# Layer-normalised linear recurrence with projection, then top-one routed expert gating

A Trainium2 kernel in raw Bass, and a series of changes to it. Each change is traced through the code, then its result is given.

In the first phase tokens pass in groups of 256: the sync engine loads `x_sb`, the vector engine takes statistics and scans the recurrence, the scalar engine normalises in place, the tensor engine transposes and multiplies, and the sync engine writes each result row with its mean and scale to the DRAM scratch `token_rows`. Alongside, Pool counts tokens per expert and scatters token ids into `slot_table`. In the second phase Pool gathers tiles of 128 tokens of one expert into the `RR` slots of `row_sb`; they are normalised, turned, multiplied by the expert's block, passed through SiLU, multiplied by the recurrence result, added to `x`, and scattered to the output. The operands of the projection, gate and expert products are split into a high and a low part. All ordering between engines and DMAs is by explicit semaphores whose waits count increments per group, tile or ring slot.

## The inputs

The reference program's inputs, by name, type and shape:

~~~text
L0_attn_inputs: float32 [4, 2048, 512]
L0_attn_A: float32 [512]
L0_attn_BC: float32 [512, 512]
L0_ffn_gate_w: float32 [8, 512]
L0_ffn_expert_w: float32 [8, 512, 512]
~~~

## The kernel

This version passes the check below. Parts that the changes do not touch are left out, as marked.

~~~python
from contextlib import ExitStack
import numpy as np
import concourse.bass as bass
from concourse import mybir
ALU = mybir.AluOpType
ACT = mybir.ActivationFunctionType
AX = mybir.AxisListType
F32 = mybir.dt.float32
F32R = mybir.dt.float32r
BF16 = mybir.dt.bfloat16
I32 = mybir.dt.int32
P = 128
EPS = 1e-5
def bass_recurrent_routed(nc, x_in, a_in, bc_in, gate_in, expert_in, out):
    BATCH, SEQ, D = x_in.shape
    E = gate_in.shape[0]
    O = bc_in.shape[1]
    TOKENS = BATCH * SEQ
    CH = D // P
    TPG = 2
    GT = TPG * P
    GROUPS = TOKENS // GT
    GPB = SEQ // GT
    BLOCKS = E * CH
    TILES = TOKENS // P + E - 1
    XR = 4
    WR = 2
    RR = 6
    OR = 3
    LOOPS = TILES // RR - 1
    ROW = D + O + 2
    TROWS = E * TOKENS // P + P
    LATE = 2
    LAST = (GROUPS - 1) % 2
    EMPTY = TOKENS
    assert D == O and BLOCKS == GROUPS and CH == 4 and WR == 2 and GPB % 4 == 0 and GROUPS % 4 == 0
    rows = nc.dram_tensor("token_rows", (TOKENS, O + 2), F32).ap()
    table = nc.dram_tensor("slot_table", (TROWS, P), I32).ap()
    table_flat = table.rearrange("r q -> (r q)").unsqueeze(1)
    x_flat = x_in.rearrange("b s d -> (b s) d")
    x_g = x_flat.rearrange("(g t p) d -> g p t d", p=P, t=TPG)
    rows_g = rows.rearrange("(g t p) d -> g p t d", p=P, t=TPG)
    out_flat = out.rearrange("b s d -> (b s) d")
    w_e = expert_in.rearrange("e (f p) c -> e f p c", p=P)
    with ExitStack() as ctx:
        def sb(name, shape, dt):
            return ctx.enter_context(nc.sbuf_tensor(name, shape, dt))
        def sem(name):
            return ctx.enter_context(nc.semaphore(name))
# ... lines 50 to 57 left out
        SIZES = {"x": XR * TPG * D, "hs": 2 * CH * GT, "s": 2 * TPG * (O + 2), "w": WR * D}
        work = sb("work", [P, sum(SIZES.values())], F32)
        at = dict(zip(SIZES, np.cumsum([0, *SIZES.values()]).tolist()))
        def part(start, *shape):
            flat = work[:, start:start + int(np.prod(shape))]
            names = "abcd"[:len(shape)]
            if len(shape) == 1:
                return flat
            return flat.rearrange(f"p ({' '.join(names)}) -> p {' '.join(names)}", **dict(zip(names, shape)))
        x_sb = part(at["x"], XR, TPG, D)
        hs = part(at["hs"], 2, CH, GT)
        s_out = part(at["s"], 2, TPG, O + 2)
        w_stage = part(at["w"], WR, D)
        hs_hi = [split[:, v, 0, :].rearrange("p (c n) -> p c n", c=CH) for v in range(2)]
# ... lines 72 to 74 left out
        bc_raw = part(at["s"], CH, O)
        empty_ids = part(at["x"] + (XR - 1) * TPG * D, TROWS).bitcast(I32)
        row_sb = part(0, RR, ROW)
        xn2 = part(RR * ROW, 2, D)
        o_sb = part(RR * ROW + 2 * D, OR, O)
        plan_at = RR * ROW + 2 * D + OR * O
        slot_tok = part(plan_at, TILES).bitcast(I32)
        assert plan_at >= at["w"] and plan_at + TILES <= sum(SIZES.values())
# ... lines 83 to 125 left out
        def bank(name, n=1):
            return ctx.enter_context(nc.psum_tensor(name, [P, n, 512], F32))
# ... lines 128 to 133 left out
        rank_ps = ps_gate[:, 0, 32:32 + TPG * E].rearrange("p (t e) -> p t e", t=TPG)
        gate_ps = ps_gate[:, 0, 64:64 + CH * E].rearrange("p (c e) -> p c e", c=CH)
        count_ps = ps_gate[:, 0, 96:96 + E]
        slot_ps = ps_gate[:, 0, 128:128 + P]
        part_ps = ps_gate[0:2 * E, 0, 256:256 + GT]
        w_ps = ps_w[:, 0, :]
        w_turned = w_ps.rearrange("p (k q) -> p k q", k=CH)
        x2_ps = [ps_xt[:, v, :] for v in range(2)]
        z_ps = [ps_s[:, v, :] for v in range(2)]
        g_ps = [ps_s[:, 2 + v, :] for v in range(2)]
        x_loaded = [sem(f"x_loaded{v}") for v in range(XR)]
        x_first = sem("x_first")
        s_stored = [sem(f"s_stored{v}") for v in range(2)]
        a_loaded = sem("a_loaded")
        bc_loaded = sem("bc_loaded")
        gate_loaded = sem("gate_loaded")
        w_loaded = [sem(f"w_loaded{v}") for v in range(WR)]
        table_empty = sem("table_empty")
        id_stored = [sem(f"id_stored{u}") for u in range(4)]
        blk_loaded = sem("blk_loaded")
        row_loaded = [sem(f"row_loaded{u}") for u in range(RR)]
        out_stored = [sem(f"out_stored{u}") for u in range(OR)]
        const_ready = sem("const_ready")
        empty_ready = sem("empty_ready")
        bc_hi_done = sem("bc_hi_done")
        bc_last_hi = sem("bc_last_hi")
        bc_lo_done = sem("bc_lo_done")
        root_loaded = sem("root_loaded")
        silu_loaded = sem("silu_loaded")
        gate_turned = sem("gate_turned")
        gate_hi_done = sem("gate_hi_done")
        gate_ready = sem("gate_ready")
        stats_done = sem("stats_done")
        dev_step = sem("dev_step")
        var_ready = sem("var_ready")
        std_ready = sem("std_ready")
# ... lines 170 to 200 left out
        slot_turned = sem("slot_turned")
        slot_tok_ready = sem("slot_tok_ready")
        tok_in_ready = sem("tok_in_ready")
        tok_out_ready = sem("tok_out_ready")
# ... lines 205 to 212 left out
        block = ctx.enter_context(nc.Block())
        def rounds(U, it, c, ring):
            return (U // ring) * it + c // ring
        def wait(engine, semaphore, count):
            if not (isinstance(count, int) and count <= 0):
                engine.wait_ge(semaphore, count)
        def block_of(whole, e, c):
            f = c % CH
            return whole[:, bass.ds(CH * (e + c // CH), CH), f * P:(f + 1) * P]
        @block.sync
        def _(sp):
            def load_x(it, c):
                nc.sync.dma_start(x_sb[:, c % XR], x_g[4 * it + c]).then_inc(x_loaded[c % XR], 16)
            def next_x(it, c):
                sp.wait_ge(xt_done, 4 * it + c + 1)
                load_x(it, c + XR)
            def store_s(it, c):
                sp.wait_ge(s_taken, TPG * (4 * it + c + 1))
                sp.wait_ge(mv_taken, 4 * it + c + 1)
                nc.sync.dma_start(rows_g[4 * it + c], s_out[:, c % 2]).then_inc(s_stored[c % 2], 16)
            def load_w(it, c):
                wait(sp, wt_done, 4 * it + c - WR + 1)
                nc.sync.dma_start(w_stage[:, c % WR], w_e[it + c // CH, c % CH]).then_inc(w_loaded[c % WR], 16)
            nc.sync.dma_start(x_sb[:, 0, 0], x_g[0][:, 0]).then_inc(x_first, 16)
            nc.sync.dma_start(x_sb[:, 0, 1:], x_g[0][:, 1:]).then_inc(x_loaded[0], 16)
            nc.sync.dma_start(gate_raw, gate_in).then_inc(gate_loaded, 16)
            with nc.allow_non_contiguous_dma(reason="512 decay factors, once"):
                nc.sync.dma_start(a_col[:, :], a_in.rearrange("(c p) -> p c", p=P)).then_inc(a_loaded, 16)
            load_x(0, 1)
            nc.sync.dma_start(bc_raw, bc_in.rearrange("(c p) o -> p c o", p=P)).then_inc(bc_loaded, 16)
            load_x(0, 2)
            for c in range(WR):
                load_w(0, c)
            sp.wait_ge(empty_ready, 1)
            nc.sync.dma_start(table.rearrange("(p r) q -> p (r q)", p=P), empty_ids).then_inc(table_empty, 16)
            sp.wait_ge(table_empty, 16)
            load_x(0, XR - 1)
            with sp.Fori(0, GROUPS // 4 - 1) as it:
                for c in range(4):
                    next_x(it, c)
                    load_w(it, c + WR)
                    store_s(it, c)
            for c in range(GROUPS - 4, GROUPS):
                if c + WR < BLOCKS:
                    load_w(0, c + WR)
                if c < GROUPS - 1:
                    store_s(0, c)
            sp.wait_ge(mv_taken, GROUPS)
            for t in range(TPG):
                sp.wait_ge(s_taken, TPG * (GROUPS - 1) + t + 1)
                nc.sync.dma_start(rows_g[GROUPS - 1][:, t], s_out[:, LAST, t]).then_inc(s_stored[LAST], 16)
        @block.gpsimd
        def _(pool):
            nc.gpsimd.memset(empty_ids, EMPTY).then_inc(empty_ready, 1)
            nc.gpsimd.memset(ident[:, :], 0.0).then_inc(const_ready, 1)
            nc.gpsimd.memset(before[:, :], 1.0).then_inc(const_ready, 1)
            nc.gpsimd.memset(ones[:, :], 1.0).then_inc(const_ready, 1)
            nc.gpsimd.memset(ones_f[:, :], 1.0).then_inc(const_ready, 1)
            nc.gpsimd.memset(id_step[:, :], 4 * GT).then_inc(const_ready, 1)
            nc.gpsimd.memset(eps_col[:, :], 4 * EPS).then_inc(const_ready, 1)
            nc.gpsimd.memset(seen[:, 0], 0.0).then_inc(const_ready, 1)
            nc.gpsimd.iota(prio[:, :, :], [[0, TPG], [-1, E]], base=E, channel_multiplier=0,
                           allow_small_or_imprecise_dtypes=True).then_inc(const_ready, 1)
            nc.gpsimd.iota(e_base[:, :, :], [[0, TPG], [TOKENS // P, E]], base=0, channel_multiplier=0,
                           allow_small_or_imprecise_dtypes=True).then_inc(const_ready, 1)
            nc.gpsimd.iota(j_col[:, :], [[0, 1]], base=0, channel_multiplier=1,
                           allow_small_or_imprecise_dtypes=True).then_inc(const_ready, 1)
            nc.gpsimd.iota(j_row[:, :], [[1, TILES]], base=0, channel_multiplier=0,
                           allow_small_or_imprecise_dtypes=True).then_inc(const_ready, 1)
            nc.gpsimd.iota(token_id[:, :, :], [[GT, 4], [P, TPG]], base=-4 * GT,
                           channel_multiplier=1).then_inc(const_ready, 1)
            pool.wait_ge(const_ready, 12)
            nc.gpsimd.affine_select(out=ident[:, :], in_=ident[:, :], compare_op=ALU.not_equal, fill=1.0,
                                    base=0, pattern=[[-1, P]], channel_multiplier=1).then_inc(const_ready, 1)
            nc.gpsimd.affine_select(out=before[:, :], in_=before[:, :], compare_op=ALU.is_gt, fill=0.0,
                                    base=0, pattern=[[1, P]], channel_multiplier=-1).then_inc(const_ready, 1)
            pool.wait_ge(const_ready, 14)
            def add_identity(it, c):
                w = w_stage[:, c % WR, (c % CH) * P:(c % CH + 1) * P]
                pool.wait_ge(w_loaded[c % WR], 16 * (rounds(4, it, c, WR) + 1))
                nc.gpsimd.tensor_tensor(w, w, ident[:, :], ALU.add).then_inc(w_ready, 1)
            def count(it, c):
                pool.wait_ge(onehot_ready, 4 * it + c + 1)
                wait(pool, rank_done, 4 * it + c)
                wait(pool, seen_ready, 4 * it + c)
                nc.gpsimd.tensor_tensor(seen[:, (c + 1) % 2], seen[:, c % 2], onehot[:, c % 2],
                                        ALU.add).then_inc(seen_ready, 1)
            def low_part(it, c):
                pool.wait_ge(hi_done, 4 * it + c + 1)
                wait(pool, s_done, TPG * (4 * it + c - 1))
                nc.gpsimd.tensor_tensor(hs_lo[c % 2], hs[:, c % 2], hs_hi[c % 2],
                                        ALU.subtract).then_inc(lo_done, 1)
            def next_ids(it, c):
                u = c % 4
                wait(pool, id_stored[u], 32 * rounds(4, it, c, 4))
                nc.gpsimd.tensor_tensor(token_id[:, u], token_id[:, u], id_step[:, :], ALU.add).then_inc(id_ready, 1)
            def scatter_ids(it, c):
                u = c % 4
                pool.wait_ge(table_empty, 16)
                pool.wait_ge(id_ready, 4 * it + c + 1)
                pool.wait_ge(slot_ready, 4 * it + c + 1)
                for t in range(TPG):
                    nc.gpsimd.indirect_dma_start(
                        out=table_flat, out_offset=bass.IndirectOffsetOnAxis(ap=slot_id[:, u, t:t + 1], axis=0),
                        in_=token_id[:, u, t:t + 1], in_offset=None,
                        bounds_check=E * TOKENS - 1, oob_is_err=False).then_inc(id_stored[u], 16)
            pool.wait_ge(bc_loaded, 16)
            nc.gpsimd.tensor_copy(bc_hi[:, CH - 1], bc_raw[:, CH - 1]).then_inc(bc_last_hi, 1)
            pool.wait_ge(bc_last_hi, 1)
            nc.gpsimd.tensor_tensor(bc_lo[:, CH - 1], bc_raw[:, CH - 1], bc_hi[:, CH - 1],
                                    ALU.subtract).then_inc(bc_lo_done, 1)
            add_identity(0, 0)
# ... lines 325 to 327 left out
            def group(it, c, left=2):
                count(it, c)
                if left >= 1:
                    low_part(it, c + 1)
                    next_ids(it, c + 1)
                scatter_ids(it, c)
                if left >= 2:
                    add_identity(it, c + 2)
            for c in range(4):
                group(0, c)
            with pool.Fori(1, GROUPS // 4 - 1) as it:
                for c in range(4):
                    group(it, c)
            for c in range(GROUPS - 4, GROUPS):
                group(0, c, left=GROUPS - 1 - c)
            for u in range(4):
                pool.wait_ge(id_stored[u], 32 * (GROUPS // 4))
            pool.wait_ge(blk_row_ready, 1)
            nc.gpsimd.indirect_dma_start(
                out=blk_i, out_offset=None, in_=table,
                in_offset=bass.IndirectOffsetOnAxis(ap=blk_row[:, 0:1], axis=0),
                bounds_check=TROWS - 1, oob_is_err=False).then_inc(blk_loaded, 16)
            def gather(it, c):
                u = c % RR
                n = RR * it + c
                if not isinstance(it, int):
                    pool.to_reg(n - RR + 1)
                pool.wait_ge(slot_tok_ready, 1)
                if isinstance(it, int) and n < RR:
                    tok = slot_tok[:, n:n + 1]
                else:
                    pool.wait_ge(tok_in_ready, n - RR + 1)
                    pool.wait_ge(o_ready, n - RR + 1)
                    tok = tok_in[:, u]
                nc.gpsimd.indirect_dma_start(
                    out=row_sb[:, u, 0:D], out_offset=None, in_=x_flat,
                    in_offset=bass.IndirectOffsetOnAxis(ap=tok, axis=0),
                    bounds_check=TOKENS - 1, oob_is_err=False).then_inc(row_loaded[u], 16)
                nc.gpsimd.indirect_dma_start(
                    out=row_sb[:, u, D:ROW], out_offset=None, in_=rows,
                    in_offset=bass.IndirectOffsetOnAxis(ap=tok, axis=0),
                    bounds_check=TOKENS - 1, oob_is_err=False).then_inc(row_loaded[u], 16)
            def scatter(it, c):
                u = c % OR
                n = RR * it + c
                if not isinstance(it, int):
                    pool.to_reg(n + 1)
                pool.wait_ge(slot_tok_ready, 1)
                pool.wait_ge(tok_out_ready, n + 1)
                pool.wait_ge(o_ready, n + 1)
                nc.gpsimd.indirect_dma_start(
                    out=out_flat, out_offset=bass.IndirectOffsetOnAxis(ap=tok_out[:, u], axis=0),
                    in_=o_sb[:, u], in_offset=None,
                    bounds_check=TOKENS - 1, oob_is_err=False).then_inc(out_stored[u], 16)
            for v in range(2):
                pool.wait_ge(s_stored[v], 16 * (GROUPS // 2 + (TPG - 1 if v == LAST else 0)))
            for c in range(RR):
                gather(0, c)
            with pool.Fori(0, LOOPS) as it:
                for c in range(RR):
                    scatter(it, c)
# ... lines 389 to 392 left out
                    gather(0, c + RR)
            for u in range(OR):
                pool.wait_ge(out_stored[u], 16 * len(range(u, TILES, OR)))
        @block.scalar
        def _(act):
            def root(it, c):
                act.wait_ge(var_ready, 4 * it + c + 1)
                wait(act, shift_ready, 4 * it + c)
                nc.scalar.activation(std2[:, :], mv[:, c % 4, :, 1], ACT.Sqrt, bias=eps_col[:, 0:1],
                                     scale=4.0).then_inc(std_ready, 1)
            def normalise(it, c, t):
                if t == 0:
                    act.wait_ge(shift_ready, 4 * it + c + 1)
                xt = x_sb[:, c % XR, t]
                nc.scalar.activation(xt, xt, ACT.Identity, bias=shift[:, c % 2, t:t + 1],
                                     scale=mv[:, c % 4, t, 1:2]).then_inc(xn_ready, 1)
            def copy_tail(it, c):
                act.wait_ge(xt_done, 4 * it + c + 1)
                wait(act, part_done, 4 * it + c)
                nc.scalar.copy(xnt_hi[:, CH // 2:], xt_ps[:, CH // 2:]).then_inc(xnt_tail, 1)
            def copy_head(it, c):
                act.wait_ge(scan_done, CH * (4 * it + c) + CH // 2)
                nc.scalar.copy(xnt_hi[:, :CH // 2], xt_ps[:, :CH // 2]).then_inc(xnt_head, 1)
            def copy_parts(it, c):
                act.wait_ge(part_done, 4 * it + c + 1)
                wait(act, score_done, 4 * it + c)
                nc.scalar.copy(score_sb[:, :], part_ps).then_inc(part_copied, 1)
            def high_part(it, c):
                act.wait_ge(scan_done, CH * (4 * it + c + 1))
                wait(act, s_done, TPG * (4 * it + c - 1))
                nc.scalar.copy(hs_hi[c % 2], hs[:, c % 2]).then_inc(hi_done, 1)
            def block_high(it, c):
                act.wait_ge(wt_done, 4 * it + c + 1)
                nc.scalar.copy(block_of(w_hi, it, c), w_turned).then_inc(w_hi_done, 1)
            def take_s(it, c):
                v = c % 2
                wait(act, s_stored[v], 16 * rounds(4, it, c, 2))
                nc.scalar.copy(s_out[:, v, :, O:O + 2], mv[:, c % 4]).then_inc(mv_taken, 1)
                for t in range(TPG):
                    act.wait_ge(s_done, TPG * (4 * it + c) + t + 1)
                    nc.scalar.copy(s_out[:, v, t, 0:O], ps_s[:, 2 * v + t, :]).then_inc(s_taken, 1)
            act.wait_ge(const_ready, 14)
            nc.scalar.activation(warm[:, :], eps_col[:, 0:1], ACT.Sqrt).then_inc(root_loaded, 1)
            root(0, 0)
            act.wait_ge(gate_turned, 1)
            nc.scalar.copy(gate_hl[:, :, 0:E], gate_ps).then_inc(gate_hi_done, 1)
            normalise(0, 0, 0)
            normalise(0, 0, 1)
            root(0, 1)
            copy_tail(0, 0)
            copy_head(0, 0)
            act.wait_ge(bc_loaded, 16)
            nc.scalar.copy(bc_hi[:, :CH - 1], bc_raw[:, :CH - 1]).then_inc(bc_hi_done, 1)
            high_part(0, 0)
            copy_parts(0, 0)
            normalise(0, 1, 0)
            normalise(0, 1, 1)
            def group(it, c, left=3, start=False):
                if left >= LATE:
                    block_high(it, c)
# ... lines 453 to 470 left out
            for c in range(4):
                group(0, c, start=(c == 0))
            with act.Fori(1, GROUPS // 4 - 1) as it:
                for c in range(4):
                    group(it, c)
# ... lines 476 to 478 left out
            for c in range(GROUPS - LATE, GROUPS):
                block_high(0, c)
            act.wait_ge(root_loaded, 1)
            nc.scalar.activation(warm[:, :], eps_col[:, 0:1], ACT.Silu).then_inc(silu_loaded, 1)
            def high_x2(it, c):
                act.wait_ge(x2_done, RR * it + c + 1)
                wait(act, z_done, RR * it + c - 1)
                nc.scalar.copy(x2_hi[c % 2], x2_ps[c % 2]).then_inc(x2_hi_done, 1)
            def silu(it, c):
                act.wait_ge(z_done, RR * it + c + 1)
                wait(act, prod_done, RR * it + c - 1)
                nc.scalar.activation(g_ps[c % 2], z_ps[c % 2], ACT.Silu).then_inc(silu_done, 1)
            def ids_in(it, c):
                wait(act, row_loaded[c % RR], 32 * rounds(RR, it, c, RR))
                nc.scalar.copy(tok_in[:, c % RR], slot_tok[:, bass.ds(RR * it + c, 1)]).then_inc(tok_in_ready, 1)
            def ids_out(it, c):
                wait(act, out_stored[c % OR], 16 * rounds(RR, it, c, OR))
                nc.scalar.copy(tok_out[:, c % OR], slot_tok[:, bass.ds(RR * it + c, 1)]).then_inc(tok_out_ready, 1)
            def tile(it, c, ahead=True):
                silu(it, c)
                high_x2(it, c + 2)
                ids_out(it, c)
                if ahead:
                    ids_in(it, c + RR)
            act.wait_ge(slot_tok_ready, 1)
            high_x2(0, 0)
            high_x2(0, 1)
            for c in range(RR):
                tile(0, c)
            with act.Fori(1, LOOPS) as it:
                for c in range(RR):
                    tile(it, c)
# ... lines 511 to 516 left out
        def _(dve):
            U = GPB
            def statistics(it, c, start=False):
                if start:
                    dve.wait_ge(x_first, 16)
                else:
                    dve.wait_ge(x_loaded[c % XR], 16 * (rounds(U, it, c, XR) + 1))
                for t in range(TPG):
                    if start and t == 1:
                        dve.wait_ge(x_loaded[0], 16)
                    last = nc.vector.bn_stats(stats[:, t, :], x_sb[:, c % XR, t])
                last.then_inc(stats_done, 1)
            def variance(it, c):
                for t in range(TPG):
                    last = nc.vector.bn_aggr(mv[:, c % 4, t], stats[:, t, :])
                last.then_inc(var_ready, 1)
            def scan(it, c):
                n = U * it + c
                v = c % 2
                dve.wait_ge(xt_done, n + 1)
                wait(dve, lo_done, n - 1)
                wait(dve, scan_done, CH * n)
                for k in range(CH):
                    if k == CH // 2:
                        dve.wait_ge(xnt_tail, n + 1)
                    start = 0.0 if c % GPB == 0 else hs[:, 1 - v, k, GT - 1:GT]
                    nc.vector.tensor_tensor_scan(hs[:, v, k, :], a_col[:, k:k + 1].to_broadcast([P, GT]),
                                                 xt_ps[:, k, :], start, ALU.mult, ALU.add).then_inc(scan_done, 1)
# ... lines 545 to 566 left out
            def low_xnt(it, c):
                n = U * it + c
                dve.wait_ge(xnt_head, n + 1)
                wait(dve, part_done, n)
                nc.vector.tensor_tensor(xnt_lo, xt_ps, xnt_hi, ALU.subtract).then_inc(xnt_lo_done, 1)
            def place(it, c, step):
                n = U * it + c
                u = c % 4
                if step == 0:
                    dve.wait_ge(rank_done, n + 1)
                    nc.vector.tensor_tensor(placed[:, :, :], rank_ps, onehot[:, c % 2], ALU.mult).then_inc(gate_step, 1)
                else:
                    dve.wait_ge(gate_step, 5 * n + 5)
                    wait(dve, id_stored[u], 32 * rounds(U, it, c, 4))
                    with nc.allow_low_precision(reason="one whole number below 2**24 and zeros: the sum is exact"):
                        nc.vector.tensor_reduce(slot_id[:, u], placed[:, :, :], AX.X, ALU.add).then_inc(slot_ready, 1)
            def route(it, c, ahead, behind=True):
# ... lines 584 to 614 left out
                for t in range(TPG):
                    last = nc.vector.tensor_scalar(onehot[:, v, t], ranked[:, t], first[:, t:t + 1], None,
                                                   ALU.is_equal)
                last.then_inc(onehot_ready, 1)
            def block_low(it, c):
                n = U * it + c
                dve.wait_ge(w_hi_done, n + 1)
                nc.vector.tensor_tensor(block_of(w_lo, U // CH * it, c), w_turned, block_of(w_hi, U // CH * it, c),
                                        ALU.subtract).then_inc(w_lo_done, 1)
            for c in range(2):
                statistics(0, c, start=(c == 0))
                dve.wait_ge(stats_done, c + 1)
                variance(0, c)
                for step in range(5):
                    deviation(0, c, step)
                if c == 0:
                    dve.wait_ge(gate_hi_done, 1)
                    nc.vector.tensor_tensor(gate_hl[:, :, E:2 * E], gate_ps, gate_hl[:, :, 0:E],
                                            ALU.subtract).then_inc(gate_ready, 1)
            dve.wait_ge(const_ready, 14)
            dve.wait_ge(a_loaded, 16)
            scan(0, 0)
            low_xnt(0, 0)
            dve.wait_ge(bc_hi_done, 1)
            nc.vector.tensor_tensor(bc_lo[:, :CH - 1], bc_raw[:, :CH - 1], bc_hi[:, :CH - 1],
                                    ALU.subtract).then_inc(bc_lo_done, 1)
            route(0, 0, False, behind=False)
            def group(it, c, left=3, start=False):
                if left >= 1:
                    scan(it, c + 1)
                    low_xnt(it, c + 1)
                if start:
# ... lines 647 to 672 left out
            def step(ins, k):
                ins.then_inc(plan_step, 1)
                dve.wait_ge(plan_step, k)
            dve.wait_ge(count_done, 1)
            step(nc.vector.tensor_scalar(tile_i[:, 0], count_ps, float(P - 1), None, ALU.add), 1)
            step(nc.vector.tensor_scalar(tile_i[:, 1], tile_i[:, 0], P.bit_length() - 1, None,
                                         ALU.logical_shift_right), 2)
            step(nc.vector.tensor_copy(tile_f[:, :], tile_i[:, 1]), 3)
            step(nc.vector.tensor_tensor_scan(tile_cum[:, :], ones_f[:, :], tile_f[:, :], 0.0, ALU.mult, ALU.add), 4)
            step(nc.vector.tensor_scalar(done[:, :], tile_cum[:, :], j_col[:, 0:1], None, ALU.is_le), 5)
            nc.vector.tensor_reduce(pick[:, 0:1], done[:, :], AX.X, ALU.add)
            step(nc.vector.tensor_tensor(done_n[:, :], done[:, :], tile_f[:, :], ALU.mult), 6)
            step(nc.vector.tensor_reduce(pick[:, 1:2], done_n[:, :], AX.X, ALU.add), 7)
            step(nc.vector.tensor_scalar(pick[:, 2:3], pick[:, 0:1], float(TOKENS // P), j_col[:, 0:1],
                                         ALU.mult, ALU.add), 8)
            nc.vector.tensor_tensor(blk_row[:, :], pick[:, 2:3], pick[:, 1:2], ALU.subtract).then_inc(blk_row_ready, 1)
            step(nc.vector.tensor_tensor(
                past, tile_cum[0:1, :].unsqueeze(1).to_broadcast([1, TILES, E]),
                j_row[0:1, :].unsqueeze(2).to_broadcast([1, TILES, E]), ALU.is_le), 9)
            step(nc.vector.tensor_reduce(e_row_f[:, :], past, AX.X, ALU.add), 10)
            nc.vector.tensor_scalar(e_row[:, :], e_row_f[:, :], float(E - 1), None, ALU.min).then_inc(e_row_ready, 1)
            for c in range(GROUPS - LATE, GROUPS - 1):
                block_low(0, c)
            dve.wait_ge(blk_loaded, 16)
            nc.vector.tensor_copy(blk_f, blk_i).then_inc(blk_f_ready, 1)
            dve.wait_ge(slot_turned, 1)
            nc.vector.tensor_copy(slot_tok[:, :], slot_ps[:, 0:TILES]).then_inc(slot_tok_ready, 1)
            block_low(0, GROUPS - 1)
            def normalise(it, c):
                row = row_sb[:, c % RR]
                dve.wait_ge(row_loaded[c % RR], 32 * (rounds(RR, it, c, RR) + 1))
                wait(dve, x2_done, RR * it + c - 1)
                nc.vector.tensor_scalar(xn2[:, c % 2], row[:, 0:D], row[:, D + O:D + O + 1], row[:, D + O + 1:ROW],
                                        ALU.subtract, ALU.mult).then_inc(xn2_ready, 1)
            def low_x2(it, c):
                dve.wait_ge(x2_hi_done, RR * it + c + 1)
                nc.vector.tensor_tensor(x2_lo[c % 2], x2_ps[c % 2], x2_hi[c % 2],
                                        ALU.subtract).then_inc(x2_lo_done, 1)
            def product(it, c):
                dve.wait_ge(silu_done, RR * it + c + 1)
                wait(dve, out_stored[c % OR], 16 * rounds(RR, it, c, OR))
                nc.vector.tensor_tensor(o_sb[:, c % OR], row_sb[:, c % RR, D:D + O], g_ps[c % 2],
                                        ALU.mult).then_inc(prod_done, 1)
            def residual(it, c):
                dve.wait_ge(prod_done, RR * it + c + 1)
                nc.vector.tensor_tensor(o_sb[:, c % OR], o_sb[:, c % OR], row_sb[:, c % RR, 0:D],
                                        ALU.add).then_inc(o_ready, 1)
            def tile(it, c, ahead=3):
                if ahead >= 3:
                    normalise(it, c + 3)
                if ahead >= 2:
                    low_x2(it, c + 2)
                product(it, c)
                residual(it, c)
# ... lines 727 to 739 left out
        def _(pe):
            pe.wait_ge(const_ready, 14)
            def turn_x(it, c):
                wait(pe, scan_done, CH * (4 * it + c))
                wait(pe, xnt_lo_done, 4 * it + c)
                for t in range(TPG):
                    pe.wait_ge(xn_ready, TPG * (4 * it + c) + t + 1)
                    for k in range(CH):
                        last = nc.tensor.transpose(xt_ps[:, k, t * P:(t + 1) * P],
                                                   x_sb[:, c % XR, t, k * P:(k + 1) * P], ident[:, :])
                last.then_inc(xt_done, 1)
            def score_parts(it, c):
                pe.wait_ge(xnt_lo_done, 4 * it + c + 1)
                wait(pe, slot_ready, 4 * it + c - 1)
                wait(pe, onehot_ready, 4 * it + c)
                for k in range(CH):
                    nc.tensor.matmul(part_ps, gate_hl[:, k], xnt_hi[:, k], start=(k == 0), stop=False)
                    last = nc.tensor.matmul(part_ps, gate_hl[:, k], xnt_lo[:, k], start=False, stop=(k == CH - 1))
                last.then_inc(part_done, 1)
            def scores(it, c):
                for t in range(TPG):
                    last = nc.tensor.transpose(score_ps[:, t], score_sb[:, t * P:(t + 1) * P],
                                               ident[0:2 * E, 0:2 * E])
                last.then_inc(score_done, 1)
            def ranks(it, c, more=True):
# ... lines 765 to 767 left out
                if more:
                    pe.wait_ge(part_copied, 4 * it + c + 2)
                nc.tensor.matmul(rank_ps, ones[:, :], e_base[:, :, :], start=True, stop=False)
                for i in range(TPG):
                    nc.tensor.matmul(rank_ps, ones[:, :], seen[:, c % 2, i].unsqueeze(1).to_broadcast([P, TPG, E]),
# ... lines 773 to 778 left out
            def turn_w(it, c):
                pe.wait_ge(w_ready, 4 * it + c + 1)
                wait(pe, w_lo_done, 4 * it + c)
                for k in range(CH):
                    last = nc.tensor.transpose(w_ps[:, k * P:(k + 1) * P],
                                               w_stage[:, c % WR, k * P:(k + 1) * P], ident[:, :])
                last.then_inc(wt_done, 1)
            def product_hi(it, c, t):
                v = c % 2
                if t == 0:
                    pe.wait_ge(hi_done, 4 * it + c + 1)
                    wait(pe, s_taken, TPG * (4 * it + c - 1))
                for k in range(CH):
                    left = hs_hi[v][:, k, t * P:(t + 1) * P]
                    nc.tensor.matmul(ps_s[:, 2 * v + t], left, bc_hi[:, k], start=(k == 0), stop=False)
                    nc.tensor.matmul(ps_s[:, 2 * v + t], left, bc_lo[:, k], start=False, stop=False)
            def product_lo(it, c, t):
                v = c % 2
                pe.wait_ge(lo_done, 4 * it + c + 1)
                for k in range(CH):
                    last = nc.tensor.matmul(ps_s[:, 2 * v + t], hs_lo[v][:, k, t * P:(t + 1) * P], bc_hi[:, k],
                                            start=False, stop=(k == CH - 1))
                last.then_inc(s_done, 1)
            def keep_warm(idle_bank, times):
                for _ in range(times):
                    nc.tensor.transpose(idle_bank[:, 0:P], ident[:, :], ident[:, :])
# ... lines 805 to 818 left out
            pe.wait_ge(bc_lo_done, 2)
            def group(it, c, turned=False, weights=True):
                if not turned:
                    turn_x(it, c + 1)
                product_hi(it, c, 0)
                product_hi(it, c, 1)
                score_parts(it, c + 1)
                product_lo(it, c, 0)
                ranks(it, c)
                scores(it, c + 1)
                product_lo(it, c, 1)
                if weights:
                    turn_w(it, c + 1)
# ... lines 832 to 855 left out
            def turn_x2(it, c):
                v = c % 2
                pe.wait_ge(xn2_ready, RR * it + c + 1)
                wait(pe, x2_lo_done, RR * it + c - 1)
                for k in range(CH):
                    last = nc.tensor.transpose(x2_ps[v][:, k * P:(k + 1) * P], xn2[:, v, k * P:(k + 1) * P],
                                               ident[:, :])
                last.then_inc(x2_done, 1)
            def expert(it, c, e):
                v = c % 2
                pe.wait_ge(x2_lo_done, RR * it + c + 1)
                wait(pe, silu_done, RR * it + c - 1)
                for k in range(CH):
                    hi, lo = x2_hi[v][:, k * P:(k + 1) * P], x2_lo[v][:, k * P:(k + 1) * P]
                    wh, wl = w_hi[:, e * CH + k], w_lo[:, e * CH + k]
                    nc.tensor.matmul(z_ps[v], hi, wh, start=(k == 0), stop=False)
                    nc.tensor.matmul(z_ps[v], hi, wl, start=False, stop=False)
                    last = nc.tensor.matmul(z_ps[v], lo, wh, start=False, stop=(k == CH - 1))
                last.then_inc(z_done, 1)
            def tile(it, c, ahead=True):
                e = nc.tensor.value_load(e_row[0:1, bass.ds(RR * it + c, 1)], min_val=0, max_val=E - 1)
                if ahead:
                    turn_x2(it, c + 1)
                expert(it, c, e)
# ... lines 880 to 889 left out
_INS = ["L0_attn_inputs", "L0_attn_A", "L0_attn_BC", "L0_ffn_gate_w", "L0_ffn_expert_w"]
def kernel(**inputs):
# ... lines 892 to 897 left out
    for name in _INS:
        a = _np.ascontiguousarray(inputs[name])
        arrays[f"in_{name}_dram"] = a
        args.append(nc.dram_tensor(f"in_{name}_dram", a.shape, _mybir.dt.from_np(a.dtype), kind="ExternalInput").ap())
    shape = inputs["L0_attn_inputs"].shape
    out = nc.dram_tensor("out_0_dram", shape, _mybir.dt.float32, kind="ExternalOutput").ap()
# ... lines 904 to 907 left out
~~~

## The check

Each version is built for the chip and then run in the instruction-level simulator with its race detector on. The run must end, and the outputs must be finite and agree with the reference within bounds. A version can fail by a data race (a PSUM bank conflict among them), a semaphore race, a deadlock, NaN or inf, wrong values, a read of memory that it has not written, or a refusal by the build. The simulator fills memory that was never written with NaN and refuses most reads of bytes that still belong to an earlier tile.

## Change 1, to the kernel above

~~~diff
--- before.py
+++ after.py
@@ -34,7 +34,7 @@
     LAST = (GROUPS - 1) % 2
     EMPTY = TOKENS
     assert D == O and BLOCKS == GROUPS and CH == 4 and WR == 2 and GPB % 4 == 0 and GROUPS % 4 == 0
-    rows = nc.dram_tensor("token_rows", (TOKENS, O + 2), F32).ap()
+    rows = nc.dram_tensor("token_rows", (TOKENS, ROW), F32).ap()
     table = nc.dram_tensor("slot_table", (TROWS, P), I32).ap()
     table_flat = table.rearrange("r q -> (r q)").unsqueeze(1)
     x_flat = x_in.rearrange("b s d -> (b s) d")
@@ -229,7 +229,7 @@
             def store_s(it, c):
                 sp.wait_ge(s_taken, TPG * (4 * it + c + 1))
                 sp.wait_ge(mv_taken, 4 * it + c + 1)
-                nc.sync.dma_start(rows_g[4 * it + c], s_out[:, c % 2]).then_inc(s_stored[c % 2], 16)
+                nc.sync.dma_start(rows_g[4 * it + c][:, :, D:ROW], s_out[:, c % 2]).then_inc(s_stored[c % 2], 16)
             def load_w(it, c):
                 wait(sp, wt_done, 4 * it + c - WR + 1)
                 nc.sync.dma_start(w_stage[:, c % WR], w_e[it + c // CH, c % CH]).then_inc(w_loaded[c % WR], 16)
@@ -260,7 +260,7 @@
             sp.wait_ge(mv_taken, GROUPS)
             for t in range(TPG):
                 sp.wait_ge(s_taken, TPG * (GROUPS - 1) + t + 1)
-                nc.sync.dma_start(rows_g[GROUPS - 1][:, t], s_out[:, LAST, t]).then_inc(s_stored[LAST], 16)
+                nc.sync.dma_start(rows_g[GROUPS - 1][:, t, D:ROW], s_out[:, LAST, t]).then_inc(s_stored[LAST], 16)
         @block.gpsimd
         def _(pool):
             nc.gpsimd.memset(empty_ids, EMPTY).then_inc(empty_ready, 1)
@@ -489,7 +489,7 @@
                 wait(act, prod_done, RR * it + c - 1)
                 nc.scalar.activation(g_ps[c % 2], z_ps[c % 2], ACT.Silu).then_inc(silu_done, 1)
             def ids_in(it, c):
-                wait(act, row_loaded[c % RR], 32 * rounds(RR, it, c, RR))
+                wait(act, row_loaded[c % RR], 16 * rounds(RR, it, c, RR))
                 nc.scalar.copy(tok_in[:, c % RR], slot_tok[:, bass.ds(RR * it + c, 1)]).then_inc(tok_in_ready, 1)
             def ids_out(it, c):
                 wait(act, out_stored[c % OR], 16 * rounds(RR, it, c, OR))
@@ -700,7 +700,7 @@
             block_low(0, GROUPS - 1)
             def normalise(it, c):
                 row = row_sb[:, c % RR]
-                dve.wait_ge(row_loaded[c % RR], 32 * (rounds(RR, it, c, RR) + 1))
+                dve.wait_ge(row_loaded[c % RR], 16 * (rounds(RR, it, c, RR) + 1))
                 wait(dve, x2_done, RR * it + c - 1)
                 nc.vector.tensor_scalar(xn2[:, c % 2], row[:, 0:D], row[:, D + O:D + O + 1], row[:, D + O + 1:ROW],
                                         ALU.subtract, ALU.mult).then_inc(xn2_ready, 1)
~~~

The change widens `token_rows` to `ROW` columns, stores `s_out` into columns `D:ROW`, and lowers the `row_loaded` waits in `ids_in` and `normalise` from 32 to 16 per round. Two things are to be checked: whether the `rows` gather delivers columns `D:ROW` of each token to `row_sb[:, u, D:ROW]`, and whether 16 per round on `row_loaded` covers every DMA that `gather` issues on it.

`CH == 4` with `P = 128` makes `D == O == 512`, so `ROW` is 1026. Both stores that the sync block makes through `rows_g` now target `D:ROW`, which leaves columns 0 to 511 of each token unwritten. The second DMA of `gather` reads `in_=rows` with an offset on axis 0 only, so `tok` picks a row and the transfer starts at its column 0. The destination `row_sb[:, u, D:ROW]` takes 514 elements per partition, which are columns 0 to 513 of the row. Of these, 512 were never written and hold NaN; only two come from `s_out`. The gather therefore does not deliver columns `D:ROW`, and it moves NaN out of `token_rows`.

`gather` issues two DMAs with `.then_inc(row_loaded[u], 16)`, 32 per round, while `normalise` waits for 16, so either DMA can satisfy it. This second fault needs both increments. The `rows` DMA reads its unwritten source before it posts its own increment, so the NaN is met first.

Verdict: it produces NaN or inf.

Result: the version produced NaN or inf.

~~~text
NonfiniteError: token_rows has 65536 nan elements, 99.61089494163424% of the runs that the gather moves
~~~

## Change 2, to the kernel above

~~~diff
--- before.py
+++ after.py
@@ -431,7 +431,7 @@
                 for t in range(TPG):
                     act.wait_ge(s_done, TPG * (4 * it + c) + t + 1)
                     nc.scalar.copy(s_out[:, v, t, 0:O], ps_s[:, 2 * v + t, :]).then_inc(s_taken, 1)
-            act.wait_ge(const_ready, 14)
+            act.wait_ge(const_ready, 13)
             nc.scalar.activation(warm[:, :], eps_col[:, 0:1], ACT.Sqrt).then_inc(root_loaded, 1)
             root(0, 0)
             act.wait_ge(gate_turned, 1)
@@ -489,7 +489,7 @@
                 wait(act, prod_done, RR * it + c - 1)
                 nc.scalar.activation(g_ps[c % 2], z_ps[c % 2], ACT.Silu).then_inc(silu_done, 1)
             def ids_in(it, c):
-                wait(act, row_loaded[c % RR], 32 * rounds(RR, it, c, RR))
+                wait(act, row_loaded[c % RR], 16 * rounds(RR, it, c, RR))
                 nc.scalar.copy(tok_in[:, c % RR], slot_tok[:, bass.ds(RR * it + c, 1)]).then_inc(tok_in_ready, 1)
             def ids_out(it, c):
                 wait(act, out_stored[c % OR], 16 * rounds(RR, it, c, OR))
@@ -631,7 +631,7 @@
                     dve.wait_ge(gate_hi_done, 1)
                     nc.vector.tensor_tensor(gate_hl[:, :, E:2 * E], gate_ps, gate_hl[:, :, 0:E],
                                             ALU.subtract).then_inc(gate_ready, 1)
-            dve.wait_ge(const_ready, 14)
+            dve.wait_ge(const_ready, 13)
             dve.wait_ge(a_loaded, 16)
             scan(0, 0)
             low_xnt(0, 0)
~~~

The change lowers the `const_ready` waits ahead of the scalar engine's `warm` activation and the vector engine's `scan(0, 0)` from 14 to 13, and the `row_loaded` wait in `ids_in` from 32 to 16 per round. Two things are to be checked: whether 13 on `const_ready` covers every constant those engines read, and whether both gathers reading `tok_in` have finished before `ids_in` rewrites it.

Twelve memsets and iotas raise `const_ready` to 12, and `pool.wait_ge(const_ready, 12)` stands before both `affine_select` calls. The Trainium skill (GPSIMD Engine Reference) has each Pool core finish its share of one instruction before the next, so 13 means the twelve and `ident`; only `before` can be open. `warm` and `root(0, 0)` read `eps_col`, one of the twelve. `scan(0, 0)` and, on the scalar engine, `copy_tail(0, 0)` wait for `xt_done`. `turn_x` raises that behind `pe.wait_ge(const_ready, 14)`, so everything either engine reads afterwards follows both selects.

`gather` adds 32 to `row_loaded[u]` per round. `ids_in(it, c + RR)` runs in `tile` after `silu(it, c)`, which waits for `z_done` of tile `RR * it + c`. That count follows `x2_lo_done`, `x2_hi_done`, `x2_done` and `xn2_ready`. The vector `normalise` raises `xn2_ready` only after `32 * (rounds(RR, it, c, RR) + 1)`. Both gathers have landed before `tok_in[:, c % RR]` is rewritten, and the lower wait meets a count already complete.

Verdict: it passes the check.

Result: the version passed the check.

## Change 3, to the kernel above

~~~diff
--- before.py
+++ after.py
@@ -34,7 +34,7 @@
     LAST = (GROUPS - 1) % 2
     EMPTY = TOKENS
     assert D == O and BLOCKS == GROUPS and CH == 4 and WR == 2 and GPB % 4 == 0 and GROUPS % 4 == 0
-    rows = nc.dram_tensor("token_rows", (TOKENS, O + 2), F32).ap()
+    rows = nc.dram_tensor("token_rows", (TOKENS, ROW), F32).ap()
     table = nc.dram_tensor("slot_table", (TROWS, P), I32).ap()
     table_flat = table.rearrange("r q -> (r q)").unsqueeze(1)
     x_flat = x_in.rearrange("b s d -> (b s) d")
@@ -143,6 +143,7 @@
         g_ps = [ps_s[:, 2 + v, :] for v in range(2)]
         x_loaded = [sem(f"x_loaded{v}") for v in range(XR)]
         x_first = sem("x_first")
+        x_copied = sem("x_copied")
         s_stored = [sem(f"s_stored{v}") for v in range(2)]
         a_loaded = sem("a_loaded")
         bc_loaded = sem("bc_loaded")
@@ -226,10 +227,12 @@
             def next_x(it, c):
                 sp.wait_ge(xt_done, 4 * it + c + 1)
                 load_x(it, c + XR)
+            def copy_x(it, c):
+                nc.sync.dma_start(rows_g[4 * it + c][:, :, 0:D], x_g[4 * it + c]).then_inc(x_copied, 16)
             def store_s(it, c):
                 sp.wait_ge(s_taken, TPG * (4 * it + c + 1))
                 sp.wait_ge(mv_taken, 4 * it + c + 1)
-                nc.sync.dma_start(rows_g[4 * it + c], s_out[:, c % 2]).then_inc(s_stored[c % 2], 16)
+                nc.sync.dma_start(rows_g[4 * it + c][:, :, D:ROW], s_out[:, c % 2]).then_inc(s_stored[c % 2], 16)
             def load_w(it, c):
                 wait(sp, wt_done, 4 * it + c - WR + 1)
                 nc.sync.dma_start(w_stage[:, c % WR], w_e[it + c // CH, c % CH]).then_inc(w_loaded[c % WR], 16)
@@ -250,17 +253,20 @@
             with sp.Fori(0, GROUPS // 4 - 1) as it:
                 for c in range(4):
                     next_x(it, c)
+                    copy_x(it, c)
                     load_w(it, c + WR)
                     store_s(it, c)
             for c in range(GROUPS - 4, GROUPS):
                 if c + WR < BLOCKS:
                     load_w(0, c + WR)
+                    for i in range(2):
+                        copy_x(0, 2 * c - (GROUPS - 4) + i)
                 if c < GROUPS - 1:
                     store_s(0, c)
             sp.wait_ge(mv_taken, GROUPS)
             for t in range(TPG):
                 sp.wait_ge(s_taken, TPG * (GROUPS - 1) + t + 1)
-                nc.sync.dma_start(rows_g[GROUPS - 1][:, t], s_out[:, LAST, t]).then_inc(s_stored[LAST], 16)
+                nc.sync.dma_start(rows_g[GROUPS - 1][:, t, D:ROW], s_out[:, LAST, t]).then_inc(s_stored[LAST], 16)
         @block.gpsimd
         def _(pool):
             nc.gpsimd.memset(empty_ids, EMPTY).then_inc(empty_ready, 1)
@@ -352,8 +358,9 @@
                 n = RR * it + c
                 if not isinstance(it, int):
                     pool.to_reg(n - RR + 1)
-                pool.wait_ge(slot_tok_ready, 1)
+                pool.wait_ge(x_copied, 16 * GROUPS)
                 if isinstance(it, int) and n < RR:
+                    pool.wait_ge(slot_tok_ready, 1)
                     tok = slot_tok[:, n:n + 1]
                 else:
                     pool.wait_ge(tok_in_ready, n - RR + 1)
@@ -489,7 +496,7 @@
                 wait(act, prod_done, RR * it + c - 1)
                 nc.scalar.activation(g_ps[c % 2], z_ps[c % 2], ACT.Silu).then_inc(silu_done, 1)
             def ids_in(it, c):
-                wait(act, row_loaded[c % RR], 32 * rounds(RR, it, c, RR))
+                wait(act, row_loaded[c % RR], 16 * rounds(RR, it, c, RR))
                 nc.scalar.copy(tok_in[:, c % RR], slot_tok[:, bass.ds(RR * it + c, 1)]).then_inc(tok_in_ready, 1)
             def ids_out(it, c):
                 wait(act, out_stored[c % OR], 16 * rounds(RR, it, c, OR))
@@ -700,7 +707,7 @@
             block_low(0, GROUPS - 1)
             def normalise(it, c):
                 row = row_sb[:, c % RR]
-                dve.wait_ge(row_loaded[c % RR], 32 * (rounds(RR, it, c, RR) + 1))
+                dve.wait_ge(row_loaded[c % RR], 16 * (rounds(RR, it, c, RR) + 1))
                 wait(dve, x2_done, RR * it + c - 1)
                 nc.vector.tensor_scalar(xn2[:, c % 2], row[:, 0:D], row[:, D + O:D + O + 1], row[:, D + O + 1:ROW],
                                         ALU.subtract, ALU.mult).then_inc(xn2_ready, 1)
~~~

The change widens `token_rows` to `ROW` columns, fills columns `0:D` with `copy_x`, makes `gather` wait on `x_copied`, and halves the `row_loaded` waits. Two things are to be checked: whether `copy_x` runs once per group so that `x_copied` reaches `16 * GROUPS`, and whether the DMAs in `gather` match both the wider `rows` and 16 per round on `row_loaded`.

The loop calls `copy_x(it, c)` for groups 0 to `GROUPS - 5`. In the tail `c + WR < BLOCKS` holds for `GROUPS - 4` and `GROUPS - 3`, where `2 * c - (GROUPS - 4) + i` gives `GROUPS - 4`, `GROUPS - 3`, then `GROUPS - 2`, `GROUPS - 1`. Each group is copied once, so `x_copied` reaches `16 * GROUPS`.

`gather` still issues two DMAs, from `x_flat` into `0:D` and from `rows` into `D:ROW`, each adding 16 to `row_loaded[u]`. Slot 0 ends its first round at 32, but the vector `normalise` waits for 16. No wait stands between the two DMAs, and the Trainium skill (DMA: Bandwidth & Descriptors) gives them no order, so either one can bring the count to 16. `normalise` reads `row[:, 0:D]` from one and the last two columns from the other, so the chip can read stale data too.

A second fault is that the `rows` gather starts at column 0 and puts `x` where the recurrence result belongs. Those values are finite and show only in the outputs; the ambiguous wait comes earlier, at the first `normalise`.

Verdict: it fails with a semaphore race.

Result: the version failed with a semaphore race.

~~~text
SemaphoreRace: DVE (I-3104) waits for semaphore $119 row_loaded0 >= 16, which can be met by Pool (I-548) (incremented it to 16) and also by Pool (I-551) (incremented it to 32): on hardware the wait may pass after either.
~~~

## Change 4, to the kernel above

This one passes the check and is taken as given; a later change starts from it.

~~~diff
--- before.py
+++ after.py
@@ -143,6 +143,8 @@
         g_ps = [ps_s[:, 2 + v, :] for v in range(2)]
         x_loaded = [sem(f"x_loaded{v}") for v in range(XR)]
         x_first = sem("x_first")
+        x_copied = sem("x_copied")
+        x_stored = [sem(f"x_stored{v}") for v in range(XR)]
         s_stored = [sem(f"s_stored{v}") for v in range(2)]
         a_loaded = sem("a_loaded")
         bc_loaded = sem("bc_loaded")
@@ -154,6 +156,8 @@
         row_loaded = [sem(f"row_loaded{u}") for u in range(RR)]
         out_stored = [sem(f"out_stored{u}") for u in range(OR)]
         const_ready = sem("const_ready")
+        pad_ready = sem("pad_ready")
+        j_row_ready = sem("j_row_ready")
         empty_ready = sem("empty_ready")
         bc_hi_done = sem("bc_hi_done")
         bc_last_hi = sem("bc_last_hi")
@@ -226,6 +230,11 @@
             def next_x(it, c):
                 sp.wait_ge(xt_done, 4 * it + c + 1)
                 load_x(it, c + XR)
+            def copy_x(it, c):
+                nc.sync.dma_start(rows_g[4 * it + c][:, :, 0:D], x_g[4 * it + c]).then_inc(x_copied, 16)
+            def store_x(it, c):
+                sp.wait_ge(x_loaded[c % XR], 16 * (rounds(4, it, c, XR) + 1))
+                nc.sync.dma_start(rows_g[4 * it + c][:, :, 0:D], x_sb[:, c % XR]).then_inc(x_stored[c % XR], 16)
             def store_s(it, c):
                 sp.wait_ge(s_taken, TPG * (4 * it + c + 1))
                 sp.wait_ge(mv_taken, 4 * it + c + 1)
~~~

## Change 5, on top of change 4

~~~diff
--- before.py
+++ after.py
@@ -34,7 +34,7 @@
     LAST = (GROUPS - 1) % 2
     EMPTY = TOKENS
     assert D == O and BLOCKS == GROUPS and CH == 4 and WR == 2 and GPB % 4 == 0 and GROUPS % 4 == 0
-    rows = nc.dram_tensor("token_rows", (TOKENS, O + 2), F32).ap()
+    rows = nc.dram_tensor("token_rows", (TOKENS, ROW), F32).ap()
     table = nc.dram_tensor("slot_table", (TROWS, P), I32).ap()
     table_flat = table.rearrange("r q -> (r q)").unsqueeze(1)
     x_flat = x_in.rearrange("b s d -> (b s) d")
@@ -156,8 +156,6 @@
         row_loaded = [sem(f"row_loaded{u}") for u in range(RR)]
         out_stored = [sem(f"out_stored{u}") for u in range(OR)]
         const_ready = sem("const_ready")
-        pad_ready = sem("pad_ready")
-        j_row_ready = sem("j_row_ready")
         empty_ready = sem("empty_ready")
         bc_hi_done = sem("bc_hi_done")
         bc_last_hi = sem("bc_last_hi")
@@ -238,7 +236,7 @@
             def store_s(it, c):
                 sp.wait_ge(s_taken, TPG * (4 * it + c + 1))
                 sp.wait_ge(mv_taken, 4 * it + c + 1)
-                nc.sync.dma_start(rows_g[4 * it + c], s_out[:, c % 2]).then_inc(s_stored[c % 2], 16)
+                nc.sync.dma_start(rows_g[4 * it + c][:, :, D:ROW], s_out[:, c % 2]).then_inc(s_stored[c % 2], 16)
             def load_w(it, c):
                 wait(sp, wt_done, 4 * it + c - WR + 1)
                 nc.sync.dma_start(w_stage[:, c % WR], w_e[it + c // CH, c % CH]).then_inc(w_loaded[c % WR], 16)
@@ -256,12 +254,17 @@
             nc.sync.dma_start(table.rearrange("(p r) q -> p (r q)", p=P), empty_ids).then_inc(table_empty, 16)
             sp.wait_ge(table_empty, 16)
             load_x(0, XR - 1)
+            for c in range(XR - 1):
+                copy_x(0, c)
             with sp.Fori(0, GROUPS // 4 - 1) as it:
                 for c in range(4):
                     next_x(it, c)
+                    store_x(it, c + XR - 1)
                     load_w(it, c + WR)
                     store_s(it, c)
             for c in range(GROUPS - 4, GROUPS):
+                if c + XR - 1 < GROUPS:
+                    store_x(0, c + XR - 1)
                 if c + WR < BLOCKS:
                     load_w(0, c + WR)
                 if c < GROUPS - 1:
@@ -269,7 +272,7 @@
             sp.wait_ge(mv_taken, GROUPS)
             for t in range(TPG):
                 sp.wait_ge(s_taken, TPG * (GROUPS - 1) + t + 1)
-                nc.sync.dma_start(rows_g[GROUPS - 1][:, t], s_out[:, LAST, t]).then_inc(s_stored[LAST], 16)
+                nc.sync.dma_start(rows_g[GROUPS - 1][:, t, D:ROW], s_out[:, LAST, t]).then_inc(s_stored[LAST], 16)
         @block.gpsimd
         def _(pool):
             nc.gpsimd.memset(empty_ids, EMPTY).then_inc(empty_ready, 1)
@@ -361,19 +364,18 @@
                 n = RR * it + c
                 if not isinstance(it, int):
                     pool.to_reg(n - RR + 1)
-                pool.wait_ge(slot_tok_ready, 1)
+                pool.wait_ge(x_copied, 16 * (XR - 1))
+                for v in range(XR):
+                    pool.wait_ge(x_stored[v], 16 * (GROUPS // XR - (1 if v < XR - 1 else 0)))
                 if isinstance(it, int) and n < RR:
+                    pool.wait_ge(slot_tok_ready, 1)
                     tok = slot_tok[:, n:n + 1]
                 else:
                     pool.wait_ge(tok_in_ready, n - RR + 1)
                     pool.wait_ge(o_ready, n - RR + 1)
                     tok = tok_in[:, u]
                 nc.gpsimd.indirect_dma_start(
-                    out=row_sb[:, u, 0:D], out_offset=None, in_=x_flat,
-                    in_offset=bass.IndirectOffsetOnAxis(ap=tok, axis=0),
-                    bounds_check=TOKENS - 1, oob_is_err=False).then_inc(row_loaded[u], 16)
-                nc.gpsimd.indirect_dma_start(
-                    out=row_sb[:, u, D:ROW], out_offset=None, in_=rows,
+                    out=row_sb[:, u], out_offset=None, in_=rows,
                     in_offset=bass.IndirectOffsetOnAxis(ap=tok, axis=0),
                     bounds_check=TOKENS - 1, oob_is_err=False).then_inc(row_loaded[u], 16)
             def scatter(it, c):
@@ -411,6 +413,7 @@
                                      scale=4.0).then_inc(std_ready, 1)
             def normalise(it, c, t):
                 if t == 0:
+                    wait(act, x_stored[c % XR], 16 * (rounds(4, it, c, XR) - (1 if c % XR < XR - 1 else 0) + 1))
                     act.wait_ge(shift_ready, 4 * it + c + 1)
                 xt = x_sb[:, c % XR, t]
                 nc.scalar.activation(xt, xt, ACT.Identity, bias=shift[:, c % 2, t:t + 1],
@@ -498,7 +501,7 @@
                 wait(act, prod_done, RR * it + c - 1)
                 nc.scalar.activation(g_ps[c % 2], z_ps[c % 2], ACT.Silu).then_inc(silu_done, 1)
             def ids_in(it, c):
-                wait(act, row_loaded[c % RR], 32 * rounds(RR, it, c, RR))
+                wait(act, row_loaded[c % RR], 16 * rounds(RR, it, c, RR))
                 nc.scalar.copy(tok_in[:, c % RR], slot_tok[:, bass.ds(RR * it + c, 1)]).then_inc(tok_in_ready, 1)
             def ids_out(it, c):
                 wait(act, out_stored[c % OR], 16 * rounds(RR, it, c, OR))
@@ -709,7 +712,7 @@
             block_low(0, GROUPS - 1)
             def normalise(it, c):
                 row = row_sb[:, c % RR]
-                dve.wait_ge(row_loaded[c % RR], 32 * (rounds(RR, it, c, RR) + 1))
+                dve.wait_ge(row_loaded[c % RR], 16 * (rounds(RR, it, c, RR) + 1))
                 wait(dve, x2_done, RR * it + c - 1)
                 nc.vector.tensor_scalar(xn2[:, c % 2], row[:, 0:D], row[:, D + O:D + O + 1], row[:, D + O + 1:ROW],
                                         ALU.subtract, ALU.mult).then_inc(xn2_ready, 1)
~~~

The change widens `token_rows` to `ROW` columns, fills columns `0:D` through `copy_x` and `store_x`, and lets `gather` fetch each row with one DMA. Two things are to be checked: whether the `x_stored` wait in `normalise` holds the in-place write of `x_sb` until that group's store has read it, and whether the `x_copied` and `x_stored` counts in `gather` cover every group.

`store_x` for group g reads `x_sb[:, g % XR]` and adds 16 to `x_stored[g % XR]`. Before its in-place `activation`, `normalise` waits for 16 * (g // 4 + 1) on slot 3 and 16 * (g // 4) on slots 0 to 2. Groups 0 to 2 go through `copy_x`, so those slots count one store fewer and each wait names its own group's store. The next load of the slot follows `xt_done`, hence `xn_ready`. No circle closes: the sync queue's waits ahead of that store are all met once `take_s` of g - 4 is done, and `normalise` of g reads the `mv[:, g % 4]` that this `take_s` copies out before reuse.

`copy_x` covers groups 0 to 2, giving 48 on `x_copied`, which is `16 * (XR - 1)`. The loop's `store_x` covers groups 3 to `GROUPS - 2`, the tail `GROUPS - 1`. Slot 3 gets `GROUPS // XR` stores and the others one fewer, exactly the counts in `gather`. Its single DMA moves all `ROW` columns and matches 16 per round on `row_loaded`.

Verdict: it passes the check.

Result: the version passed the check.

## Change 6, on top of change 5

~~~diff
--- before.py
+++ after.py
@@ -144,7 +144,6 @@
         x_loaded = [sem(f"x_loaded{v}") for v in range(XR)]
         x_first = sem("x_first")
         x_copied = sem("x_copied")
-        x_stored = [sem(f"x_stored{v}") for v in range(XR)]
         s_stored = [sem(f"s_stored{v}") for v in range(2)]
         a_loaded = sem("a_loaded")
         bc_loaded = sem("bc_loaded")
@@ -230,9 +229,6 @@
                 load_x(it, c + XR)
             def copy_x(it, c):
                 nc.sync.dma_start(rows_g[4 * it + c][:, :, 0:D], x_g[4 * it + c]).then_inc(x_copied, 16)
-            def store_x(it, c):
-                sp.wait_ge(x_loaded[c % XR], 16 * (rounds(4, it, c, XR) + 1))
-                nc.sync.dma_start(rows_g[4 * it + c][:, :, 0:D], x_sb[:, c % XR]).then_inc(x_stored[c % XR], 16)
             def store_s(it, c):
                 sp.wait_ge(s_taken, TPG * (4 * it + c + 1))
                 sp.wait_ge(mv_taken, 4 * it + c + 1)
@@ -254,19 +250,17 @@
             nc.sync.dma_start(table.rearrange("(p r) q -> p (r q)", p=P), empty_ids).then_inc(table_empty, 16)
             sp.wait_ge(table_empty, 16)
             load_x(0, XR - 1)
-            for c in range(XR - 1):
-                copy_x(0, c)
             with sp.Fori(0, GROUPS // 4 - 1) as it:
                 for c in range(4):
                     next_x(it, c)
-                    store_x(it, c + XR - 1)
+                    copy_x(it, c)
                     load_w(it, c + WR)
                     store_s(it, c)
             for c in range(GROUPS - 4, GROUPS):
-                if c + XR - 1 < GROUPS:
-                    store_x(0, c + XR - 1)
                 if c + WR < BLOCKS:
                     load_w(0, c + WR)
+                    for i in range(2):
+                        copy_x(0, 2 * c - (GROUPS - 4) + i)
                 if c < GROUPS - 1:
                     store_s(0, c)
             sp.wait_ge(mv_taken, GROUPS)
@@ -364,11 +358,8 @@
                 n = RR * it + c
                 if not isinstance(it, int):
                     pool.to_reg(n - RR + 1)
-                pool.wait_ge(x_copied, 16 * (XR - 1))
-                for v in range(XR):
-                    pool.wait_ge(x_stored[v], 16 * (GROUPS // XR - (1 if v < XR - 1 else 0)))
+                pool.wait_ge(slot_tok_ready, 1)
                 if isinstance(it, int) and n < RR:
-                    pool.wait_ge(slot_tok_ready, 1)
                     tok = slot_tok[:, n:n + 1]
                 else:
                     pool.wait_ge(tok_in_ready, n - RR + 1)
@@ -413,7 +404,6 @@
                                      scale=4.0).then_inc(std_ready, 1)
             def normalise(it, c, t):
                 if t == 0:
-                    wait(act, x_stored[c % XR], 16 * (rounds(4, it, c, XR) - (1 if c % XR < XR - 1 else 0) + 1))
                     act.wait_ge(shift_ready, 4 * it + c + 1)
                 xt = x_sb[:, c % XR, t]
                 nc.scalar.activation(xt, xt, ACT.Identity, bias=shift[:, c % 2, t:t + 1],
~~~

The change removes `store_x` and `x_stored`, fills columns `0:D` of `token_rows` with `copy_x` for the groups, and leaves `gather` waiting on `slot_tok_ready` in place of `x_copied` and `x_stored`. Two things are to be checked: whether the `copy_x` calls cover each group exactly once, and whether every `copy_x` write has landed before `gather` reads `rows`.

The loop runs `copy_x(it, c)` for groups 0 to `GROUPS - 5`. In the tail `c + WR < BLOCKS` holds for `GROUPS - 4` and `GROUPS - 3`, and `2 * c - (GROUPS - 4) + i` yields `GROUPS - 4`, `GROUPS - 3`, `GROUPS - 2`, `GROUPS - 1`. Each group is copied exactly once into `0:D`, apart from the `D:ROW` columns of `store_s`. The copies read `x_g`, so `normalise` may overwrite `x_sb` without a wait on them.

Before the first `gather`, Pool waits on `s_stored[v]`. For `LAST`, which is 1, the count is `16 * (GROUPS // 2 + 1)`, the full total including both stores of group `GROUPS - 1`. The sync engine issues those two after every `copy_x`. The slowest dimension of both kinds of DMA is 128, so each runs on all sixteen DMA engines. The Trainium skill (DMA: Bandwidth & Descriptors) states that an engine's semaphore increment lands only after every earlier write from that engine. The sixteen increments of the last store therefore place every `copy_x` write before the first read of `rows`.

Verdict: it passes the check.

Result: the version passed the check.

## Change 7, on top of change 5

~~~diff
--- before.py
+++ after.py
@@ -144,7 +144,6 @@
         x_loaded = [sem(f"x_loaded{v}") for v in range(XR)]
         x_first = sem("x_first")
         x_copied = sem("x_copied")
-        x_stored = [sem(f"x_stored{v}") for v in range(XR)]
         s_stored = [sem(f"s_stored{v}") for v in range(2)]
         a_loaded = sem("a_loaded")
         bc_loaded = sem("bc_loaded")
@@ -230,9 +229,6 @@
                 load_x(it, c + XR)
             def copy_x(it, c):
                 nc.sync.dma_start(rows_g[4 * it + c][:, :, 0:D], x_g[4 * it + c]).then_inc(x_copied, 16)
-            def store_x(it, c):
-                sp.wait_ge(x_loaded[c % XR], 16 * (rounds(4, it, c, XR) + 1))
-                nc.sync.dma_start(rows_g[4 * it + c][:, :, 0:D], x_sb[:, c % XR]).then_inc(x_stored[c % XR], 16)
             def store_s(it, c):
                 sp.wait_ge(s_taken, TPG * (4 * it + c + 1))
                 sp.wait_ge(mv_taken, 4 * it + c + 1)
@@ -254,19 +250,17 @@
             nc.sync.dma_start(table.rearrange("(p r) q -> p (r q)", p=P), empty_ids).then_inc(table_empty, 16)
             sp.wait_ge(table_empty, 16)
             load_x(0, XR - 1)
-            for c in range(XR - 1):
-                copy_x(0, c)
             with sp.Fori(0, GROUPS // 4 - 1) as it:
                 for c in range(4):
                     next_x(it, c)
-                    store_x(it, c + XR - 1)
+                    copy_x(it, c)
                     load_w(it, c + WR)
                     store_s(it, c)
             for c in range(GROUPS - 4, GROUPS):
-                if c + XR - 1 < GROUPS:
-                    store_x(0, c + XR - 1)
                 if c + WR < BLOCKS:
                     load_w(0, c + WR)
+                    for i in range(2):
+                        copy_x(0, 2 * c - (GROUPS - 4) + i)
                 if c < GROUPS - 1:
                     store_s(0, c)
             sp.wait_ge(mv_taken, GROUPS)
@@ -364,9 +358,7 @@
                 n = RR * it + c
                 if not isinstance(it, int):
                     pool.to_reg(n - RR + 1)
-                pool.wait_ge(x_copied, 16 * (XR - 1))
-                for v in range(XR):
-                    pool.wait_ge(x_stored[v], 16 * (GROUPS // XR - (1 if v < XR - 1 else 0)))
+                pool.wait_ge(x_copied, 16 * GROUPS)
                 if isinstance(it, int) and n < RR:
                     pool.wait_ge(slot_tok_ready, 1)
                     tok = slot_tok[:, n:n + 1]
@@ -413,7 +405,6 @@
                                      scale=4.0).then_inc(std_ready, 1)
             def normalise(it, c, t):
                 if t == 0:
-                    wait(act, x_stored[c % XR], 16 * (rounds(4, it, c, XR) - (1 if c % XR < XR - 1 else 0) + 1))
                     act.wait_ge(shift_ready, 4 * it + c + 1)
                 xt = x_sb[:, c % XR, t]
                 nc.scalar.activation(xt, xt, ACT.Identity, bias=shift[:, c % 2, t:t + 1],
~~~

The change replaces `store_x` and `x_stored` with DRAM-to-DRAM `copy_x` calls in the loop and tail, and makes `gather` wait for `16 * GROUPS` on `x_copied`. Two things are to be checked: whether `copy_x` runs exactly once per group so that `x_copied` reaches that count, and whether rounds of `gather` without a `slot_tok_ready` wait are ordered by `tok_in_ready` and `o_ready`.

Inside the loop `copy_x(it, c)` names groups 0 to `GROUPS - 5`. The tail passes `c + WR < BLOCKS` for `GROUPS - 4` and `GROUPS - 3`, and `2 * c - (GROUPS - 4) + i` gives the pairs `GROUPS - 4`, `GROUPS - 3` and `GROUPS - 2`, `GROUPS - 1`. That makes `GROUPS` copies of 16 each, so `16 * GROUPS` is the total of `x_copied`: the wait is reachable, and it means every copy has landed.

For `n < RR`, `gather` waits for `slot_tok_ready` and reads `slot_tok`. From `n = RR` it reads `tok_in[:, u]` after `tok_in_ready` and `o_ready` reach `n - RR + 1`. Each `ids_in` runs behind `act.wait_ge(slot_tok_ready, 1)`, and the one for tile n makes increment `n - RR + 1`, so the ids are in place. `o_ready` at that count is `residual` of tile `n - RR`, the last reader of `row_sb[:, u]`. `ids_in` rewrites `tok_in[:, u]` after 16 * (n // RR) on `row_loaded[u]`; with one DMA per round, the earlier gather has finished.

Verdict: it passes the check.

Result: the version passed the check.
